# A change to a kernel

A Trainium2 kernel in raw Bass. Each change is traced through the code before it is run; then its result is given, and at the end why.

## The inputs

From the reference program:

~~~python
kernel_name = 'mk_decoder_postln_d4_seqx_r8_b44de6'
~~~

The reference program's inputs, by name, type and shape:

~~~text
x: float32 [4, 512, 128]
ctx_1024: float32 [4, 77, 128]
mask_1x1xSxS2_ik0: int32 [1, 1, 512, 77]
L0_attn_Wq: float32 [128, 128]
L0_attn_bq: float32 [128]
L0_attn_Wk: float32 [128, 128]
L0_attn_bk: float32 [128]
L0_attn_Wv: float32 [128, 128]
L0_attn_bv: float32 [128]
L0_attn_Wo: float32 [128, 128]
L0_attn_bo: float32 [128]
L0_xattn_Wk1: float32 [16, 128, 8]
L0_xattn_Wv1: float32 [16, 128, 8]
L0_xattn_Wq1: float32 [16, 128, 8]
L0_xattn_Wo1: float32 [128, 128]
L0_xattn_bo1: float32 [128]
L0_xattn_Wk2: float32 [16, 128, 8]
L0_xattn_Wv2: float32 [16, 128, 8]
L0_xattn_Wq2: float32 [16, 128, 8]
L0_xattn_Wo2: float32 [128, 128]
L0_xattn_bo2: float32 [128]
L0_xattn_Wf: float32 [128, 128]
L0_xattn_bf: float32 [128]
L0_xattn_g1: float32 [128]
L0_xattn_b1: float32 [128]
L0_xattn_g2: float32 [128]
L0_xattn_b2: float32 [128]
L0_xattn_g3: float32 [128]
L0_xattn_b3: float32 [128]
L0_ffn_w_int8: int32 [128, 128]
L0_ffn_weight_scale: float32 []
L0_ffn_bias: float32 [128]
L1_attn_Wq: float32 [128, 128]
L1_attn_bq: float32 [128]
L1_attn_Wk: float32 [128, 128]
L1_attn_bk: float32 [128]
L1_attn_Wv: float32 [128, 128]
L1_attn_bv: float32 [128]
L1_attn_Wo: float32 [128, 128]
L1_attn_bo: float32 [128]
L1_xattn_Wq: float32 [128, 128]
L1_xattn_bq: float32 [128]
L1_xattn_Wk: float32 [128, 128]
L1_xattn_bk: float32 [128]
L1_xattn_Wv: float32 [128, 128]
L1_xattn_bv: float32 [128]
L1_xattn_Wo: float32 [128, 128]
L1_xattn_bo: float32 [128]
L1_ffn_Wr: float32 [128, 8]
L1_ffn_br: float32 [8]
L1_ffn_W1: float32 [8, 128, 512]
L1_ffn_b1: float32 [8, 512]
L1_ffn_W2: float32 [8, 512, 128]
L1_ffn_b2: float32 [8, 128]
L2_attn_encoder_hidden_states: float32 [1, 256, 128]
L2_attn_scorer_logits: float32 [1, 256]
L2_attn_ln1_g: float32 [128]
L2_attn_ln1_b: float32 [128]
L2_attn_c_attn_w: float32 [128, 384]
L2_attn_c_attn_b: float32 [384]
L2_attn_attn_proj_w: float32 [128, 128]
L2_attn_attn_proj_b: float32 [128]
L2_attn_lnx_g: float32 [128]
L2_attn_lnx_b: float32 [128]
L2_attn_q_attn_w: float32 [128, 128]
L2_attn_q_attn_b: float32 [128]
L2_attn_x_kv_w: float32 [128, 256]
L2_attn_x_kv_b: float32 [256]
L2_attn_x_proj_w: float32 [128, 128]
L2_attn_x_proj_b: float32 [128]
L2_attn_ln2_g: float32 [128]
L2_attn_ln2_b: float32 [128]
L2_attn_fc_w: float32 [128, 512]
L2_attn_fc_b: float32 [512]
L2_attn_mlp_proj_w: float32 [512, 128]
L2_attn_mlp_proj_b: float32 [128]
L2_xattn_Wq: float32 [128, 128]
L2_xattn_bq: float32 [128]
L2_xattn_Wk: float32 [128, 128]
L2_xattn_bk: float32 [128]
L2_xattn_Wv: float32 [128, 128]
L2_xattn_bv: float32 [128]
L2_xattn_Wo: float32 [128, 128]
L2_xattn_bo: float32 [128]
L2_ffn_Wr: float32 [128, 16]
L2_ffn_br: float32 [16]
L2_ffn_W1: float32 [16, 128, 512]
L2_ffn_b1: float32 [16, 512]
L2_ffn_W2: float32 [16, 512, 128]
L2_ffn_b2: float32 [16, 128]
L3_attn_in_proj_weight: float32 [3072, 128]
L3_attn_in_proj_bias: float32 [3072]
L3_attn_out_proj_weight: float32 [128, 1024]
L3_attn_out_proj_bias: float32 [128]
L3_xattn_Wq: float32 [128, 128]
L3_xattn_bq: float32 [128]
L3_xattn_Wk: float32 [128, 128]
L3_xattn_bk: float32 [128]
L3_xattn_Wv: float32 [128, 128]
L3_xattn_bv: float32 [128]
L3_xattn_Wo: float32 [128, 128]
L3_xattn_bo: float32 [128]
L3_ffn_ws1: float32 [128, 128]
L3_ffn_bs1: float32 [128]
L3_ffn_ws2: float32 [128, 128]
L3_ffn_bs2: float32 [128]
L3_ffn_We1: float32 [31, 128, 128]
L3_ffn_Be1: float32 [31, 128]
L3_ffn_We2: float32 [31, 128, 128]
L3_ffn_Be2: float32 [31, 128]
L3_ffn_Wr: float32 [128, 31]
L3_ffn_br: float32 [31]
~~~

## The kernel

This version passes the check below. Parts that the changes do not touch are left out, as marked.

~~~python
from contextlib import ExitStack
import numpy as np
import concourse.bass as bass
from concourse import mybir
F32 = mybir.dt.float32
BF16 = mybir.dt.bfloat16
I32 = mybir.dt.int32
ALU = mybir.AluOpType
ACT = mybir.ActivationFunctionType
AX_X = mybir.AxisListType.X
P = 128
B, S, D = 4, 512, 128
QT = S // P
Q_SLOTS, K_SLOTS, C_SLOTS = 3, 2, 3
# ... lines 15 to 21 left out
HG = 4
MASKED = -(2.0 ** 100)
F1, FT1 = 512, 4
E1, E2, E3 = 8, 16, 32
K1, K2, K3 = 1, 2, 3
LH, LD = 16, 64
LP = LH * LD
BAND = [(kt, qt) for qt in range(QT) for kt in range(max(qt - 1, 0), min(qt + 2, QT))]
PACKED = (
    [("ident", P), ("rot", P), ("cos", S), ("sin", S), ("band", len(BAND) * P)]
    + [(f"{n}_{w}", D) for n in ("L0a", "L0s", "L0c", "L1a", "L1c", "L2s", "L2c", "L2x", "L3c")
       for w in ("wq", "wk", "wv", "wo")]
    + [(f"{n}_{w}", 1) for n in ("L0a", "L1a", "L1c", "L2s", "L2c", "L2x", "L3c") for w in ("bq", "bk")]
# ... lines 35 to 43 stand in the diff
    + [(f"{n}_bo", D) for n in ("L0a", "L0s", "L0c", "L1a", "L1c", "L2s", "L2c", "L2x", "L3c")]
    + [("bf", D), ("q8_b", D), ("mlp_b", D), ("br1", E1), ("br2", E2), ("br3", E3 - 1), ("scorer", SE)]
)
def offsets(names):
    at, out = 0, {}
# ... lines 49 to 53 left out
PACK_AT, PACK_W = offsets(PACKED)
ROW_AT, ROW_W = offsets(ROWS)
def since(eng, sem, n):
    if n > 0:
        eng.wait_ge(sem, n)
class Own:
    def __init__(self, eng, sem):
        self.eng, self.sem, self.n = eng, sem, 0
    def mark(self, ins):
        ins.then_inc(self.sem, 1)
        self.n += 1
    def wait(self):
        since(self.eng, self.sem, self.n)
class Stage:
    def __init__(self, nc, *names):
        self.nc, self.names = nc, names
    def __enter__(self):
        self.ctx = ExitStack()
        self.sems = [self.ctx.enter_context(self.nc.semaphore(n)) for n in self.names]
        self.block_ctx = ExitStack()
        self.block = self.block_ctx.enter_context(self.nc.Block())
        return self.block, *self.sems
    def __exit__(self, *e):
        self.block_ctx.__exit__(*e)
        if e[0] is None:
            numbers = sorted(s.num for s in self.sems)
            starts = [n for n in numbers if n - 1 not in numbers]
            ends = [n for n in numbers if n + 1 not in numbers]
            for first, last in zip(starts, ends):
                self.nc.gpsimd.sem_clear(range(first, last + 1))
            self.nc.all_engine_barrier()
        self.ctx.__exit__(*e)
        return False
# ... lines 87 to 89 left out
        self.masks, self.rope, self.bias, self.local, self.own_keys = masks, rope, bias, local, own_keys
        self.kn = min(nk, P)
        self.kt = (nk + P - 1) // P
        self.wide = self.kt > 1
# ... lines 94 to 116 left out
    def __init__(self, kind, u, att=None, post=None, dest=None, affine=None):
        self.kind, self.u, self.att, self.post, self.dest, self.affine = kind, u, att, post, dest, affine
# ... lines 119 to 126 left out
        self.at = []
# ... lines 128 to 157 left out
        if job.kind in ("load", "unload"):
# ... lines 159 to 185 left out
        first = 1 if job.kind == "quantized" else 0
# ... lines 187 to 225 left out
        begin = max(self.max_end, self.ready[u] + self.lead(job))
# ... lines 227 to 269 left out
        for i, (when, ends) in enumerate(self.exp_at):
# ... lines 271 to 289 left out
        before = self.before.get(job)
# ... lines 291 to 373 left out
        ring = K_SLOTS if job.att.wide else C_SLOTS
# ... lines 375 to 378 left out
        self.before, last = {}, {}
# ... lines 380 to 384 left out
        queue = sorted(self.at, key=lambda x: x[0:2])
        items = {item: self.needs(item) for _, _, item in queue}
        stream = {"max": None, "exp": None, "values": None}
        for _, _, item in queue:
# ... lines 389 to 393 left out
        self.order, self.use, self.roots = [], {}, {}
# ... lines 395 to 433 left out
def build(nc, io):
    ctx = ExitStack()
    with ctx:
        def sb(name, shape, dt=F32):
            return ctx.enter_context(nc.sbuf_tensor(name, shape, dt))
        def ps(name, shape):
            return ctx.enter_context(nc.psum_tensor(name, shape, F32))
        pack = sb("pack", [P, PACK_W])
        rows = sb("rows", [3, ROW_W], BF16)
        def col(name, a=0, b=None):
            at, width = PACK_AT[name]
            return pack[:, at + a:at + (width if b is None else b)]
        def row(name):
            at, width = ROW_AT[name]
            return rows[:, at:at + width]
        ident = col("ident")
        ones = sb("ones", [3, P], BF16)
        ident_bf = sb("ident_bf", [P, 2, P], BF16)
        masks_bf = sb("masks_bf", [P, 2, 6 * P], BF16)
        ctx_mask_q = sb("ctx_mask_q", [P, QT * SC], BF16)
# ... lines 454 to 459 stand in the diff
        hres = sb("hres", [P, B, QT, D])
# ... lines 461 to 464 left out
        work = sb("work", [P, 4, S])
# ... lines 466 to 470 left out
        o_raw = sb("o_raw", [P, S])
        probs = sb("probs", [P, 2, HG, S])
# ... lines 473 to 476 left out
        ot = sb("ot", [P, QT, D])
        oT = sb("oT", [P, S])
# ... lines 479 to 490 left out
        gates = sb("gates", [P, B, QT, 32])
        r1 = sb("r1", [P, QT])
        e_b2 = sb("e_b2", [32, 3, D])
        gatesT = work[0:32]
        experts = values[:].rearrange("p k t h e -> p (k t h e)").rearrange("p (r n) -> p r n", r=4)
        ring = experts.rearrange("p r n -> p (r n)")
# ... lines 497 to 502 left out
        hid = sb("hid", [P, FT1, S])
        psM = ps("psM", [P, 4, 512])
        psE = ps("psE", [P, 2, 512])
        psA = ps("psA", [P, 512])
        psB = ps("psB", [P, 512])
# ... lines 508 to 513 stand in the diff
            mask_k_i = work[0:SC, 1, :].bitcast(I32)
            w_q8_i = work[:, 2, 0:D].bitcast(I32)
            mask_f = hres[:].rearrange("p u t d -> p (u t d)")[:, 0:6 * P]
# ... lines 517 to 520 left out
            def _(sp):
                sp.dma_start(row_f, io["rows"]).then_inc(loads, 16)
                sp.dma_start(mask_f, io["masks"]).then_inc(loads, 16)
                sp.dma_start(mask_q_i, io["mask_q"]).then_inc(loads, 16)
                sp.dma_start(mask_k_i, io["mask_k"]).then_inc(loads, 16)
                sp.dma_start(w_q8_i, io["w_q8"]).then_inc(loads, 16)
# ... lines 527 to 532 left out
                for hb in range(2):
# ... lines 534 to 536 left out
                    for k in range(C_SLOTS):
                        sp.dma_start(kc_stack[64 * hb + R_BIAS:64 * hb + R_MAX, k],
                                     zeros_bf[:, 0:SC].unsqueeze(1).to_broadcast([3, H // 2, SC])).then_inc(zeroed, 16)
                sp.wait_ge(zeroed, 16 * 2 * (K_SLOTS + C_SLOTS))
                sp.wait_ge(halves_cast, 2)
                for both in (ident_bf, masks_bf):
                    for lo in (0, 64):
                        sp.dma_start(both[lo:lo + 64, 1, :], both[64 - lo:128 - lo, 0, :]).then_inc(rolled, 16)
                sp.wait_ge(row_parts, 1)
                sp.dma_start(rows[1:2, :], row_mid).then_inc(rolled, 16)
                sp.dma_start(rows[2:3, :], row_low).then_inc(rolled, 16)
                sp.wait_ge(rolled, 16 * 6)
                sp.wait_ge(loads, 16 * 12)
# ... lines 550 to 555 stand in the diff
                nc.gpsimd.memset(c_values[:], 0.0).then_inc(cast, 1)
                pool.wait_ge(cast, 5)
                nc.gpsimd.memset(c_values[0:SC], 1.0)
                nc.gpsimd.memset(gates[:], 1.0)
                nc.gpsimd.memset(ones[:], 1.0)
                nc.gpsimd.memset(half[:], -0.5)
            @block.scalar
            def _(act):
                act.wait_ge(loads, 16 * 12)
            @block.vector
            def _(dve):
                me = Own(dve, own)
                nc.vector.memset(values[:], 1.0)
# ... lines 569 to 574 stand in the diff
                nc.vector.tensor_scalar(ctx_mask_k[0:SC, :], mask_k_i, 0.0, MASKED, ALU.is_equal, ALU.mult)
                nc.vector.tensor_scalar(w_q8[:], w_q8_i, col("wscale"), None, ALU.mult)
# ... lines 577 to 584 left out
                dve.sem_inc(row_parts, 1)
# ... lines 586 to 598 left out
        def layer_norm(me, out, src, eps):
            n = src.shape[1]
            for t in range(n):
                last = nc.vector.bn_stats(stats[:, t, :], src[:, t, :])
                me.mark(last)
            me.wait()
            for t in range(n):
                me.mark(nc.vector.bn_aggr(mean_var[:, 0, t, :], stats[:, t, :]))
            me.wait()
            me.mark(nc.vector.tensor_scalar(var_eps[:, 0:n], mean_var[:, 0, 0:n, 1], eps, None, ALU.add))
            me.wait()
            inverse_root(me, rstd[:, 0:n], var_eps[:, 0:n])
            for t in range(n):
                me.mark(nc.vector.tensor_scalar(out[:, t, :], src[:, t, :], mean_var[:, 0, t, 0:1], rstd[:, t:t + 1],
                                                ALU.subtract, ALU.mult))
            me.wait()
        def turn(pe, out, src, n=QT):
            for t in range(n):
                last = nc.tensor.transpose(out[:, t * P:(t + 1) * P], src[:, t, :], ident)
            return last
# ... lines 619 to 634 left out
        def exp_mask(c, k):
# ... lines 636 to 639 left out
            if c.masks == "given":
                return ctx_mask_k, 0, 0, S
            return None
# ... lines 643 to 649 stand in the diff
                if c.wide:
# ... lines 651 to 655 left out
            for j in atts:
# ... lines 657 to 659 left out
                ring, like = (K_SLOTS if c.wide else C_SLOTS), [i for i in atts if i.att.wide == c.wide]
# ... lines 661 to 702 left out
            with Stage(nc, "max_scored", "max_taken", "exp_scored", "exp_taken", "pv_done", "x_full0", "x_full1",
# ... lines 704 to 956 left out
                def _(act):
                    for item in order:
# ... lines 959 to 977 left out
                        elif task == "exp":
# ... lines 979 to 985 left out
                            nc.scalar.activation(probs[0:c.kn, m % 2, heads[0]:heads[-1] + 1, q0:S],
                                                 psE[0:c.kn, n % 2, 0:len(heads) * (S - q0)].rearrange(
                                                     "p (h q) -> p h q", h=len(heads)), ACT.Exp).then_inc(exp_taken, 1)
                        elif task == "rows_evac":
                            m = job
                            both = 2 * m.job.att.set_heads
                            src, free = wait_full(act, m, "rows")
                            if m.n >= 2:
                                act.wait_ge(rows_moved[m.n % 2], plan.sets[m.n - 2].moved)
                            nc.scalar.copy(max_rows[0:both, m.n % 2, :], src[0:both, :].bitcast(BF16)[:, 0:S])\
                                .then_inc(free, 1)
                        elif task == "o_copy":
                            e = job
                            b = use[e, "values"][0]
                            act.wait_ge(pv_done, e.key0 + e.job.att.kt)
# ... lines 1001 to 1006 stand in the diff
                        elif task == "turn_evac":
                            src, free = wait_full(act, job, "turn")
                            if turn_before[job]:
                                wait_full(act, turn_before[job], "out")
                            nc.scalar.copy(oT[:], src[:, :]).then_inc(free, 1)
                        elif task == "gelu":
                            f = item[2]
                            src, free = wait_full(act, job, "hidden", f)
# ... lines 1015 to 1018 left out
                            nc.scalar.activation(hid[:, f, :], src[:, :], ACT.Gelu_apprx_tanh,
                                                 bias=col("fc_b", f, f + 1)).then_inc(free, 1)
# ... lines 1021 to 1339 left out
            def per_token(ap):
                return ap.unsqueeze(2).to_broadcast(wide)
# ... lines 1342 to 1348 left out
        def choose(me, top, lg, pr, pk, gt, per_token, iota):
# ... lines 1350 to 1355 left out
            for k in range(top):
# ... lines 1357 to 1368 left out
                else:
                    me.mark(nc.vector.tensor_tensor(lg, pk, per_token(r1[:]), ALU.mult))
                    me.wait()
                    me.mark(nc.vector.tensor_tensor(gt, gt, lg, ALU.add))
                if k < top - 1:
# ... lines 1374 to 1381 stand in the diff
            only_act = func != ACT.Relu
# ... lines 1383 to 1386 left out
            with Stage(nc, "w_loaded0", "w_loaded1", "w_loaded2", "w_loaded3", "r_full", "r_max", "r_exp", "g_ready", "b_full", "b_free", "a_full", "a_free",
# ... lines 1388 to 1390 left out
                w_loaded = [w_loaded0, w_loaded1, w_loaded2, w_loaded3]
# ... lines 1392 to 1398 left out
                def _(sp):
                    for n in range(J // per_slot):
                        since(sp, down, per_slot * (n - RING + 1))
                        sp.dma_start(experts[:, n % RING, :], io[weights][n % (n_exp // per_slot)])\
                            .then_inc(w_loaded[n % RING], 16)
                    if store is not None:
                        for u in range(B):
                            sp.wait_ge(x_done, u + 1)
                            sp.dma_start(store(u), xt[:, u:u + 1]).then_inc(stored, 16)
                        sp.wait_ge(stored, 16 * B)
# ... lines 1409 to 1412 left out
                def _(pe):
                    def up(j):
                        u = j // n_exp
                        n = j // per_slot
                        pe.wait_ge(w_loaded[n % RING], 16 * (n // RING + 1))
                        for f in range(ft):
                            n = ft * j + f
                            if only_act:
                                since(pe, act_h, n - 1)
                            elif n % 2 == 0:
                                since(pe, act_h, n // 2 - 1)
                            else:
                                since(pe, dve_h, n // 2 - 1)
                            nc.tensor.matmul(hidden_bank(n), w_of(j, True, f), xT[:, u, :], start=True, stop=True)\
                                .then_inc(h_full, 1)
                    def down_proj(j):
                        hidden_taken(pe, ft * (j + 1))
                        since(pe, taken, j - 1)
                        for t in range(QT):
                            for f in range(ft):
                                last = nc.tensor.matmul(psO[:, j % 2, t * P:(t + 1) * P],
                                                        probs[:, j % 2, f, t * P:(t + 1) * P], w_of(j, False, f),
                                                        start=f == 0, stop=f == ft - 1)
                        last.then_inc(down, 1)
# ... lines 1437 to 1458 left out
                    if store is None:
                        for u in range(B):
                            pe.wait_ge(x_done, u + 1)
                            since(pe, a_free, B + u)
                            turn(pe, psA, xt[:, u]).then_inc(a_full, 1)
                def hidden(eng, j, f):
                    u, n = j // n_exp, ft * j + f
                    e = j % n_exp
                    eng.wait_ge(h_full, n + 1)
                    if f < 2:
                        since(eng, down, j - 1)
                    return probs[:, j % 2, f, :], hidden_bank(n), col(b1, e * ft + f, e * ft + f + 1)
# ... lines 1471 to 1478 stand in the diff
                        for e in range(n_exp):
                            j = u * n_exp + e
                            for f in range(ft):
                                if only_act or (ft * j + f) % 2 == 0:
                                    out, src, bias = hidden(act, j, f)
                                    nc.scalar.activation(out, src, func, bias=bias).then_inc(act_h, 1)
                            if e == 0:
                                act.wait_ge(a_full, u + 1)
                                nc.scalar.copy(gatesT[0:n_exp, u, :], psA[0:n_exp, :]).then_inc(a_free, 1)
                    if store is None:
                        for u in range(B):
                            act.wait_ge(a_full, B + u + 1)
                            nc.scalar.copy(xT[:, u, :], psA[:]).then_inc(a_free, 1)
# ... lines 1492 to 1732 left out
                def _(pool):
                    me = Own(pool, own_pool3)
                    for item in order:
                        task, i = item[0:2]
                        if task == "add":
                            n = 4 * i + item[2]
                            pool.wait_ge(weighted, n + 1)
                            both = weighed[n % 2][:, :, 0:2, :]
                            me.mark(nc.gpsimd.tensor_tensor(both, both, weighed[n % 2][:, :, 2:4, :], ALU.add))
                            me.wait()
                            since(pool, projected, n - 2)
                            nc.gpsimd.tensor_tensor(summed[n % 3], weighed[n % 2][:, :, 0, :], weighed[n % 2][:, :, 1, :],
                                                    ALU.add).then_inc(added, 1)
                    pool.wait_ge(spread, 8 * QT)
                    nc.gpsimd.memset(q_stack[:], 1.0)
# ... lines 1748 to 1759 left out
        linear = {"linear": (col("wf"), row("bf")), "quantized": (w_q8[:], row("q8_b"))}
        segment(Plan([[
# ... lines 1762 to 1765 left out
            Job("linear", u, post="tail", dest=xt[:, u]),
# ... lines 1767 to 1774 stand in the diff
            Job("att", u, L2c, "inner2", yt[:, u], ("ln2_g", "ln2_b")),
# ... lines 1776 to 1782 stand in the diff
        ] for u in range(B)]), linear)
        moe_stage(3, E3, E3 - 1, K3, 1, ACT.Gelu, "experts3", 4, residuals=2,
                  store=lambda u: io["out"].rearrange("b (t p) d -> p b t d", p=P)[:, u:u + 1])
def kernel(**a):
# ... lines 1787 to 1796 left out
        hb, d, pr = m // 64, m // 8 % 8, m % 8
# ... lines 1798 to 1810 left out
    j = np.arange(S)
    dist = j[:, None] - j[None, :]
# ... lines 1813 to 1819 stand in the diff
    kv = a["L2_attn_x_kv_w"]
    cb, kb = a["L2_attn_c_attn_b"], a["L2_attn_x_kv_b"]
# ... lines 1822 to 1847 left out
    t["fc"] = a["L2_attn_fc_w"]
    t["fc_b"] = a["L2_attn_fc_b"].reshape(FT1, P).T
# ... lines 1850 to 1857 stand in the diff
    t["l3_bv"] = a["L3_attn_in_proj_bias"][2 * LP:].reshape(LP // P, P).T
    t["l3_bo"] = a["L3_attn_out_proj_bias"][:, None]
    r["bf"], r["q8_b"], r["mlp_b"] = a["L0_xattn_bf"], a["L0_ffn_bias"], a["L2_attn_mlp_proj_b"]
    r["br1"], r["br2"], r["br3"] = a["L1_ffn_br"], a["L2_ffn_br"], a["L3_ffn_br"]
    r["scorer"] = a["L2_attn_scorer_logits"][0]
    def experts(w1, w2):
# ... lines 1864 to 1869 stand in the diff
    mask = a["mask_1x1xSxS2_ik0"][0, 0]
    feature, local_j, head = np.arange(P)[:, None, None], np.arange(4)[None, :, None], np.arange(32)[None, None, :]
    sum_heads = (head == 2 * local_j + feature // LD).astype(f)
    arrays = {
# ... lines 1874 to 1877 left out
        "rows": np.concatenate([np.asarray(r[n], f).reshape(1, w) for n, w in ROWS], 1),
        "mask_q": mask.reshape(QT, P, SC).transpose(1, 0, 2).reshape(P, QT * SC),
# ... lines 1880 to 1887 stand in the diff
        "in_w": a["L3_attn_in_proj_weight"].T,
        "out_w": a["L3_attn_out_proj_weight"].T.reshape(LP // P, P, D).transpose(1, 0, 2),
        "sum_heads": sum_heads.reshape(P, 4 * 32),
        "spread_heads": np.tile(sum_heads.transpose(2, 1, 0), (4, 1, 1)).reshape(P, 4 * P),
# ... lines 1892 to 1894 left out
    io = {k: nc.dram_tensor(f"{k}_dram", v.shape, mybir.dt.from_np(v.dtype), kind="ExternalInput").ap()
          for k, v in arrays.items()}
    io["out"] = nc.dram_tensor("out_dram", (B, S, D), F32, kind="ExternalOutput").ap()
# ... lines 1898 to 1900 left out
~~~

## The check

Each version is built for the chip and then run in the instruction-level simulator with its race detector on. The run must end, and the outputs must be finite and agree with the reference within bounds. A version can fail by a data race, a semaphore race, a deadlock, NaN or inf, wrong values, a read of memory that it has not written, or a refusal by the build. The simulator fills memory that was never written with NaN and refuses most reads of bytes that still belong to an earlier tile.

## Change 1, to the kernel above

~~~diff
--- before.py
+++ after.py
@@ -35,9 +35,9 @@
     + [("wf", D), ("g1", 1), ("b1", 1), ("g2", D), ("b2", D), ("g3", D), ("b3", D), ("wscale", 1)]
     + [(f"{n}_{w}", 1) for n in ("ln1", "lnx", "ln2") for w in ("g", "b")]
     + [("fc", F1), ("fc_b", FT1), ("mlp", FT1 * D), ("enc", SE)]
-    + [("wr1", E1), ("wr2", E2), ("wr3", E3 - 1), ("e1_b1", E1 * FT1), ("e2_b1", E2 * FT1), ("e3_b1", E3)]
+    + [("wr1", E1), ("wr2", E2), ("wr3", E3 - 1), ("e3_b1", E3)]
     + [("l3_bq", LP // P), ("l3_bk", LP // P), ("l3_bv", LP // P), ("l3_bo", 1)]
-    + [("iota", 32)]
+    + [("iota", 48), ("ids", B * QT), ("lane", 1), ("dump1", 1), ("dump2", 1)]
 )
 ROWS = (
     [(f"{n}_bv", D) for n in ("L0a", "L1a", "L1c", "L2s", "L2c", "L2x", "L3c")]
@@ -454,6 +454,10 @@
         ctx_mask_k = sb("ctx_mask_k", [P, S], BF16)
         zeros_bf = sb("zeros_bf", [3, S], BF16)
         w_q8 = sb("w_q8", [P, D])
+        earlier_bf = sb("earlier_bf", [P, 2, P], BF16)
+        picked_bf = sb("picked_bf", [P, (B * QT + 1) * E2], BF16)
+        slot_i = sb("slot_i", [P, K2, B * QT], I32)
+        y_slot = sb("y_slot", [P, 3, 1], I32)
         xt = sb("xt", [P, B, QT, D])
         xT = sb("xT", [P, B, S])
         yt = sb("yt", [P, B, QT, D])
@@ -508,6 +512,20 @@
         psO = psM[:, 2:4, :]
         loads = ctx.enter_context(nc.semaphore("loads"))
         loads3 = ctx.enter_context(nc.semaphore("loads3"))
+        cleared = ctx.enter_context(nc.semaphore("cleared"))
+        sorted_rows = [nc.dram_tensor(f"sorted{li}", ((B * QT * top + n_exp - 1) * P, D + 2), F32, kind="Internal").ap()
+                       for li, n_exp, top in ((1, E1, K1), (2, E2, K2))]
+        CLEARS = 5
+        def clear_sorted_rows():
+            zeros = hid[:].rearrange("p a s -> p (a s)")
+            n = 0
+            for rows_of_stage in sorted_rows:
+                to = rows_of_stage.rearrange("(p r) w -> p (r w)", p=P)
+                for a in range(0, to.shape[1], FT1 * S):
+                    b = min(a + FT1 * S, to.shape[1])
+                    nc.scalar.dma_start(to[:, a:b], zeros[:, 0:b - a]).then_inc(cleared, 16)
+                    n += 1
+            assert n == CLEARS
         with Stage(nc, "cast", "zeroed", "halves_cast", "rolled", "row_parts", "own") as (
                 block, cast, zeroed, halves_cast, rolled, row_parts, own):
             mask_q_i = work[:, 0, 0:QT * SC].bitcast(I32)
@@ -550,6 +568,7 @@
             @block.gpsimd
             def _(pool):
                 nc.gpsimd.memset(zeros_bf[:], 0.0).then_inc(cast, 1)
+                nc.gpsimd.memset(hid[:], 0.0)
                 nc.gpsimd.memset(k_stack[:], 1.0).then_inc(cast, 1)
                 nc.gpsimd.memset(kc_stack[:], 1.0).then_inc(cast, 1)
                 nc.gpsimd.memset(q_stack[:], 1.0).then_inc(cast, 1)
@@ -569,6 +588,8 @@
                 me.mark(nc.vector.memset(ctx_mask_k[:], 0.0))
                 dve.wait_ge(loads, 16 * 12)
                 nc.vector.tensor_copy(ident_bf[:, 0, :], ident).then_inc(halves_cast, 1)
+                nc.vector.tensor_scalar(earlier_bf[:, 0, :], mask_f[:, 0:P], 0.0, None, ALU.is_lt)
+                nc.vector.memset(earlier_bf[:, 1, :], 1.0)
                 nc.vector.tensor_copy(masks_bf[:, 0, :], mask_f).then_inc(halves_cast, 1)
                 nc.vector.tensor_scalar(ctx_mask_q[:], mask_q_i, 0.0, MASKED, ALU.is_equal, ALU.mult)
                 me.wait()
@@ -643,7 +664,7 @@
         def flat(ap):
             return ap.rearrange("p t d -> p (t d)")
         bias_kept = [False] * K_SLOTS
-        def segment(plan, weights):
+        def segment(plan, weights, meanwhile=None):
             order, use = plan.order, plan.use
             def k_side(job):
                 c = job.att
@@ -1001,6 +1022,8 @@
                             if e.n:
                                 wait_full(act, plan.groups[e.n - 1], "gather")
                             nc.scalar.copy(o_raw[:], x_bank[b][:, :]).then_inc(x_free[b], 1)
+                            if meanwhile is not None and e.n == 0:
+                                meanwhile()
                         elif task == "turn_evac" and job.kind == "quantized":
                             src, free = wait_full(act, job, "turn")
                             nc.scalar.copy(xT[:, job.u, :], src[:, :]).then_inc(free, 1)
@@ -1374,8 +1397,373 @@
                     me.mark(nc.vector.scalar_tensor_tensor(out=pr, in0=pk, scalar=-4.0, in1=pr, op0=ALU.mult,
                                                            op1=ALU.add))
                 me.wait()
+        def routed_experts(li, n_exp, top, weights, ahead=None):
+            G = B * QT
+            NT = G * top + n_exp - 1
+            RW = D + 2
+            WIDE = 2 * FT1 * P + FT1
+            W_SLOTS, X_SLOTS, Y_SLOTS = 5, 3, 3
+            LAST_ROW = top * B * S
+            sorted_x = sorted_rows[li - 1]
+            by_token = nc.dram_tensor(f"by_token{li}", (LAST_ROW + P, D), F32, kind="Internal").ap()
+            def words(tile, a, *shape):
+                n = int(np.prod(shape))
+                names = " ".join("abc"[0:len(shape)])
+                sizes = {k: v for k, v in zip("abc", shape)}
+                return tile[:, a:a + n].rearrange(f"p ({names}) -> p {names}", **sizes)
+            probs_f = probs[:].rearrange("p a h s -> p (a h s)")
+            hid_f, work_f = (t[:].rearrange("p a s -> p (a s)") for t in (hid, work))
+            hres_f = hres[:].rearrange("p u t d -> p (u t d)")
+            ot_f = ot[:].rearrange("p t d -> p (t d)")
+            rows_of = [words(probs_f, 0, G, RW), words(ring, 0, G, RW)][0:top]
+            late = G * RW + 32
+            w_slot = [hid_f[:, 0:WIDE], work_f[:, 0:WIDE], ring[:, late:late + WIDE], ring[:, 0:WIDE],
+                      ring[:, WIDE:2 * WIDE]]
+            x_in = words(work_f, WIDE, X_SLOTS, RW)
+            hidden = words(probs_f, G * RW, 2, FT1, P)
+            x_turned = words(probs_f, G * RW + 2 * FT1 * P, 2, P)
+            y_out = words(probs_f, G * RW + 2 * FT1 * P + 2 * P, Y_SLOTS, D)
+            lg, pr = words(o_raw, 0, G, n_exp), words(o_raw, 256, G, n_exp)
+            picks = [words(ot_f, 256 * j, G, n_exp) for j in range(2)]
+            tmp, rank = words(oT, 0, G, n_exp), words(oT, 256, G, n_exp)
+            grid, chosen = words(hres_f, 0, NT, n_exp), words(hres_f, NT * n_exp, NT, n_exp)
+            at = [2 * NT * n_exp]
+            def small(n):
+                at[0] += n
+                return hres_f[:, at[0] - n:at[0]]
+            count, tiles, begin, base = (small(n_exp) for _ in range(4))
+            ends = [small(16 + n_exp) for _ in range(2)]
+            expert_f, valid, first_tile = (small(NT) for _ in range(3))
+            expert_i, keep_i, dump_i = (small(NT).bitcast(I32) for _ in range(3))
+            peak_r, sum_r, first_r = (small(G) for _ in range(3))
+            gatesT = xT[0:32]
+            gate_all = gates[:].rearrange("p u t e -> p (u t) e")[:, :, 0:n_exp]
+            wide = [P, G, n_exp]
+            table = [P, NT, n_exp]
+            def per_token(ap):
+                return ap.unsqueeze(2).to_broadcast(wide)
+            def id_of(rows_i):
+                return rows_i.bitcast(I32)[..., D + 1:D + 2]
+            with Stage(nc, "logits_full", "r_max", "r_exp", "copied", "picked", "ranked", "placeable", "placed", "listed",
+                       "g_full", "g_taken", "b_full", "b_taken", "w_loaded0", "w_loaded1", "w_loaded2", "w_loaded3",
+                       "w_loaded4", "x_loaded0", "x_loaded1", "x_loaded2", "t_full", "t_taken", "ua_full", "uv_full",
+                       "act_h", "dve_h", "down", "y_ready", "y_sent0", "y_sent1", "y_sent2", "y_back0", "y_back1",
+                       "y_back2", "y_back3", "x_done", "x_full", "x_free", "own") as (
+                           block, logits_full, r_max, r_exp, copied, picked, ranked, placeable, placed, listed,
+                           g_full, g_taken, b_full, b_taken, w_loaded0, w_loaded1, w_loaded2, w_loaded3,
+                           w_loaded4, x_loaded0, x_loaded1, x_loaded2, t_full, t_taken, ua_full, uv_full,
+                           act_h, dve_h, down, y_ready, y_sent0, y_sent1, y_sent2, y_back0, y_back1,
+                           y_back2, y_back3, x_done, x_full, x_free, own):
+                w_loaded = [w_loaded0, w_loaded1, w_loaded2, w_loaded3, w_loaded4]
+                x_loaded = [x_loaded0, x_loaded1, x_loaded2]
+                y_sent = [y_sent0, y_sent1, y_sent2]
+                y_back = [y_back0, y_back1, y_back2, y_back3]
+                def wait_loaded(eng, sems, i):
+                    eng.wait_ge(sems[i % len(sems)], 16 * (i // len(sems) + 1))
+                @block.sync
+                def _(sp):
+                    sp.wait_ge(listed, 1)
+                    for i in range(NT):
+                        e = sp.value_load(expert_i[0:1, i:i + 1], min_val=0, max_val=n_exp - 1)
+                        since(sp, down, i - W_SLOTS + 1)
+                        if i == 3:
+                            sp.wait_ge(placed, 16 * G * top)
+                        sp.dma_start(w_slot[i % W_SLOTS], io[weights][bass.ds(e, 1)].rearrange("o p w -> p (o w)"))\
+                            .then_inc(w_loaded[i % W_SLOTS], 16)
+                        if i == 2:
+                            sp.wait_ge(placed, 16 * G * top)
+                        for n in (range(3) if i == 2 else (i,) if i > 2 else ()):
+                            since(sp, t_full, n - X_SLOTS + 1)
+                            since(sp, y_ready, n - X_SLOTS + 1)
+                            sp.dma_start(x_in[:, n % X_SLOTS], sorted_x[n * P:(n + 1) * P, :])\
+                                .then_inc(x_loaded[n % X_SLOTS], 16)
+                    sp.wait_ge(b_taken, B)
+                    for i in range(NT - Y_SLOTS, NT):
+                        wait_loaded(sp, y_sent, i)
+                    for u in range(B):
+                        for j in range(top):
+                            first = j * B * S + u * S
+                            to = hres[:, u] if j == 0 else xT[:, u].rearrange("p (t d) -> p t d", d=D)
+                            sp.dma_start(to, by_token[first:first + S, :].rearrange("(t p) d -> p t d", p=P))\
+                                .then_inc(y_back[u], 16)
+                @block.tensor
+                def _(pe):
+                    out = psA[:, 0:G * n_exp]
+                    nc.tensor.matmul(out.rearrange("p (g e) -> p g e", e=n_exp), ones[0:3, :],
+                                     row(f"br{li}").unsqueeze(1).to_broadcast([3, G, n_exp]), start=True, stop=False)
+                    for g in range(G):
+                        last = nc.tensor.matmul(out[:, g * n_exp:(g + 1) * n_exp],
+                                                xT[:, g // QT, g % QT * P:(g % QT + 1) * P], col(f"wr{li}"),
+                                                start=False, stop=g == G - 1)
+                    last.then_inc(logits_full, 1)
+                    pe.wait_ge(picked, 1)
+                    out = psB[:, 0:(G + 1) * n_exp]
+                    nc.tensor.matmul(out, earlier_bf[:, 0, :], picked_bf[:, 0:(G + 1) * n_exp], start=True, stop=False)
+                    for g in range(G):
+                        last = nc.tensor.matmul(
+                            out[:, (g + 1) * n_exp:(G + 1) * n_exp].rearrange("p (g e) -> p g e", e=n_exp),
+                            earlier_bf[:, 1, :],
+                            picked_bf[:, g * n_exp:(g + 1) * n_exp].unsqueeze(1).to_broadcast([P, G - g, n_exp]),
+                            start=False, stop=g == G - 1)
+                    last.then_inc(ranked, 1)
+                    pe.wait_ge(picked, 2)
+                    for u in range(B):
+                        for t in range(QT):
+                            last = nc.tensor.transpose(psM[0:n_exp, u, t * P:(t + 1) * P], gates[:, u, t, 0:n_exp], ident)
+                        last.then_inc(g_full, 1)
+                    for u in range(B):
+                        pe.wait_ge(g_taken, u + 1)
+                        since(pe, b_taken, u - 1)
+                        for t in range(QT):
+                            last = nc.tensor.matmul(psE[:, u % 2, t * P:(t + 1) * P], gatesT[0:n_exp, u, t * P:(t + 1) * P],
+                                                    e_b2[0:n_exp, li - 1, :], start=True, stop=True)
+                        last.then_inc(b_full, 1)
+                    def turned(i):
+                        wait_loaded(pe, x_loaded, i)
+                        since(pe, t_taken, i - 1)
+                        nc.tensor.transpose(psE[:, i % 2, 0:P], x_in[:, i % X_SLOTS, 0:D], ident).then_inc(t_full, 1)
+                    def up(i):
+                        wait_loaded(pe, w_loaded, i)
+                        pe.wait_ge(t_taken, i + 1)
+                        since(pe, act_h, i - 1)
+                        since(pe, dve_h, i - 1)
+                        w = w_slot[i % W_SLOTS]
+                        for f in range(FT1):
+                            last = nc.tensor.matmul(psM[:, 2 * (i % 2) + f // 2, f % 2 * P:(f % 2 + 1) * P],
+                                                    w[:, f * P:(f + 1) * P], x_turned[:, i % 2], start=True, stop=True)
+                            if f == 1:
+                                last.then_inc(ua_full, 1)
+                        last.then_inc(uv_full, 1)
+                    def down_proj(i):
+                        pe.wait_ge(act_h, i + 1)
+                        pe.wait_ge(dve_h, i + 1)
+                        since(pe, y_ready, i - 1)
+                        w = w_slot[i % W_SLOTS]
+                        out = (psA, psB)[i % 2][:, 0:D]
+                        for f in range(FT1):
+                            last = nc.tensor.matmul(out, hidden[:, i % 2, f, :], w[:, (FT1 + f) * P:(FT1 + f + 1) * P],
+                                                    start=f == 0, stop=f == FT1 - 1)
+                        last.then_inc(down, 1)
+                    pe.wait_ge(b_taken, B)
+                    pe.wait_ge(placeable, 1)
+                    turned(0)
+                    turned(1)
+                    up(0)
+                    for i in range(NT):
+                        if i + 2 < NT:
+                            turned(i + 2)
+                        if i + 1 < NT:
+                            up(i + 1)
+                        down_proj(i)
+                    for u in range(B):
+                        pe.wait_ge(x_done, u + 1)
+                        since(pe, x_free, u - 1)
+                        turn(pe, psE[:, u % 2, :], xt[:, u]).then_inc(x_full, 1)
+                @block.scalar
+                def _(act):
+                    for j in range(top):
+                        nc.scalar.copy(rows_of[j][:, :, 0:D], xt[:].rearrange("p u t d -> p (u t) d")).then_inc(copied, 1)
+                    act.wait_ge(r_max, 1)
+                    nc.scalar.activation(lg, lg, ACT.Exp).then_inc(r_exp, 1)
+                    act.wait_ge(logits_full, 1)
+                    for u in range(B):
+                        act.wait_ge(g_full, u + 1)
+                        nc.scalar.copy(gatesT[0:n_exp, u, :], psM[0:n_exp, u, :]).then_inc(g_taken, 1)
+                    if ahead is not None:
+                        ahead()
+                    def turned(i):
+                        act.wait_ge(t_full, i + 1)
+                        since(act, uv_full, i - 1)
+                        nc.scalar.copy(x_turned[:, i % 2], psE[:, i % 2, 0:P]).then_inc(t_taken, 1)
+                    turned(0)
+                    for i in range(NT):
+                        if i + 1 < NT:
+                            turned(i + 1)
+                        act.wait_ge(ua_full, i + 1)
+                        since(act, down, i - 1)
+                        for f in range(2):
+                            last = nc.scalar.activation(hidden[:, i % 2, f, :], psM[:, 2 * (i % 2), f * P:(f + 1) * P],
+                                                        ACT.Relu, bias=w_slot[i % W_SLOTS][:, 2 * FT1 * P + f:2 * FT1 * P + f + 1])
+                        last.then_inc(act_h, 1)
+                    for u in range(B):
+                        act.wait_ge(x_full, u + 1)
+                        nc.scalar.copy(xT[:, u, :], psE[:, u % 2, :]).then_inc(x_free, 1)
+                @block.vector
+                def _(dve):
+                    me = Own(dve, own)
+                    for j in range(top):
+                        nc.vector.tensor_scalar(id_of(rows_of[j]).rearrange("p g o -> p (g o)"), col("ids"),
+                                                float(j * B * S), None, ALU.add)
+                    for pad in ends:
+                        nc.vector.memset(pad, 0.0)
+                    me.mark(nc.vector.memset(picked_bf[:, G * n_exp:(G + 1) * n_exp], 0.0))
+                    dve.wait_ge(logits_full, 1)
+                    src = psA[:, 0:G * n_exp].rearrange("p (g e) -> p g e", e=n_exp)
+                    iota = col("iota", 0, n_exp).unsqueeze(1).to_broadcast(wide)
+                    me.mark(nc.vector.tensor_reduce(peak_r, src, AX_X, ALU.max))
+                    me.wait()
+                    me.mark(nc.vector.tensor_tensor(lg, src, per_token(peak_r), ALU.subtract))
+                    me.wait()
+                    dve.sem_inc(r_max, 1)
+                    dve.wait_ge(r_exp, 1)
+                    me.mark(nc.vector.tensor_reduce(sum_r, lg, AX_X, ALU.add))
+                    me.wait()
+                    me.mark(nc.vector.reciprocal(sum_r, sum_r))
+                    me.wait()
+                    me.mark(nc.vector.tensor_tensor(pr, lg, per_token(sum_r), ALU.mult))
+                    me.wait()
+                    for j in range(top):
+                        gate = rows_of[j][:, :, D]
+                        me.mark(nc.vector.tensor_reduce(gate, pr, AX_X, ALU.max))
+                        me.wait()
+                        me.mark(nc.vector.tensor_tensor(tmp, pr, per_token(gate), ALU.not_equal))
+                        me.wait()
+                        me.mark(nc.vector.scalar_tensor_tensor(out=tmp, in0=tmp, scalar=64.0, in1=iota, op0=ALU.mult,
+                                                               op1=ALU.add))
+                        me.wait()
+                        me.mark(nc.vector.tensor_reduce(first_r, tmp, AX_X, ALU.min))
+                        me.wait()
+                        me.mark(nc.vector.tensor_tensor(picks[j], iota, per_token(first_r), ALU.is_equal))
+                        me.wait()
+                        if j < top - 1:
+                            me.mark(nc.vector.scalar_tensor_tensor(out=pr, in0=picks[j], scalar=-4.0, in1=pr, op0=ALU.mult,
+                                                                   op1=ALU.add))
+                            me.wait()
+                    both = picked_bf[:, 0:G * n_exp].rearrange("p (g e) -> p g e", e=n_exp)
+                    if top == 1:
+                        me.mark(nc.vector.tensor_copy(both, picks[0]))
+                    else:
+                        me.mark(nc.vector.tensor_tensor(both, picks[0], picks[1], ALU.add))
+                    me.wait()
+                    dve.sem_inc(picked, 1)
+                    me.mark(nc.vector.tensor_tensor(gate_all, picks[0], per_token(rows_of[0][:, :, D]), ALU.mult))
+                    if top == 2:
+                        me.mark(nc.vector.tensor_tensor(tmp, picks[1], per_token(rows_of[1][:, :, D]), ALU.mult))
+                        me.wait()
+                        me.mark(nc.vector.tensor_tensor(gate_all, gate_all, tmp, ALU.add))
+                    me.wait()
+                    dve.sem_inc(picked, 1)
+                    dve.wait_ge(ranked, 1)
+                    within = psB[:, 0:G * n_exp].rearrange("p (g e) -> p g e", e=n_exp)
+                    me.mark(nc.vector.tensor_copy(count, psB[:, G * n_exp:(G + 1) * n_exp]))
+                    me.wait()
+                    me.mark(nc.vector.tensor_scalar(tiles, count, P / 2 - 0.5, 1.0 / P, ALU.add, ALU.mult))
+                    me.wait()
+                    me.mark(nc.vector.tensor_scalar(tiles, tiles, 12582912.0, None, ALU.add))
+                    me.wait()
+                    me.mark(nc.vector.tensor_scalar(tiles, tiles, -12582912.0, None, ALU.add))
+                    me.wait()
+                    me.mark(nc.vector.tensor_copy(ends[0][:, 16:16 + n_exp], tiles))
+                    me.wait()
+                    a, b, s = ends[0], ends[1], 1
+                    while s < n_exp:
+                        me.mark(nc.vector.tensor_tensor(b[:, 16:16 + n_exp], a[:, 16:16 + n_exp],
+                                                        a[:, 16 - s:16 - s + n_exp], ALU.add))
+                        me.wait()
+                        a, b, s = b, a, 2 * s
+                    end = a[:, 16:16 + n_exp]
+                    me.mark(nc.vector.tensor_tensor(begin, end, tiles, ALU.subtract))
+                    me.wait()
+                    me.mark(nc.vector.tensor_scalar(base, begin, float(P), None, ALU.mult))
+                    me.wait()
+                    me.mark(nc.vector.tensor_tensor(rank, within, base.unsqueeze(1).to_broadcast(wide), ALU.add))
+                    me.wait()
+                    for j in range(top):
+                        me.mark(nc.vector.tensor_tensor(tmp, picks[j], rank, ALU.mult))
+                        me.wait()
+                        me.mark(nc.vector.tensor_reduce(first_r, tmp, AX_X, ALU.add))
+                        me.wait()
+                        me.mark(nc.vector.tensor_copy(slot_i[:, j, :], first_r))
+                        me.wait()
+                        dve.sem_inc(placeable, 1)
+                    tile_no = col("iota", 0, NT)
+                    me.mark(nc.vector.tensor_tensor(grid, end.unsqueeze(1).to_broadcast(table),
+                                                    tile_no.unsqueeze(2).to_broadcast(table), ALU.is_le))
+                    me.wait()
+                    me.mark(nc.vector.tensor_reduce(expert_f, grid, AX_X, ALU.add))
+                    me.wait()
+                    me.mark(nc.vector.tensor_scalar(expert_f, expert_f, float(n_exp - 1), None, ALU.min))
+                    me.wait()
+                    me.mark(nc.vector.tensor_copy(expert_i, expert_f))
+                    me.wait()
+                    dve.sem_inc(listed, 1)
+                    me.mark(nc.vector.tensor_tensor(chosen, col("iota", 0, n_exp).unsqueeze(1).to_broadcast(table),
+                                                    expert_f.unsqueeze(2).to_broadcast(table), ALU.is_equal))
+                    me.wait()
+                    me.mark(nc.vector.tensor_tensor(grid, chosen, count.unsqueeze(1).to_broadcast(table), ALU.mult))
+                    me.wait()
+                    me.mark(nc.vector.tensor_reduce(valid, grid, AX_X, ALU.add))
+                    me.wait()
+                    me.mark(nc.vector.tensor_tensor(grid, chosen, begin.unsqueeze(1).to_broadcast(table), ALU.mult))
+                    me.wait()
+                    me.mark(nc.vector.tensor_reduce(first_tile, grid, AX_X, ALU.add))
+                    me.wait()
+                    me.mark(nc.vector.tensor_tensor(first_tile, first_tile, tile_no, ALU.subtract))
+                    me.wait()
+                    me.mark(nc.vector.scalar_tensor_tensor(out=valid, in0=first_tile, scalar=float(P), in1=valid,
+                                                           op0=ALU.mult, op1=ALU.add))
+                    me.wait()
+                    me.mark(nc.vector.tensor_scalar(valid, valid, col("lane"), None, ALU.is_gt))
+                    me.wait()
+                    nc.vector.tensor_scalar(keep_i, valid, -1.0, None, ALU.mult)
+                    me.mark(nc.vector.tensor_scalar(dump_i, valid, 1.0, col(f"dump{top}"), ALU.subtract, ALU.mult))
+                    me.wait()
+                    for u in range(B):
+                        dve.wait_ge(b_full, u + 1)
+                        nc.vector.tensor_tensor(flat(yt[:, u]), psE[:, u % 2, :], flat(xt[:, u]), ALU.add)\
+                            .then_inc(b_taken, 1)
+                    def finished(i):
+                        dve.wait_ge(down, i + 1)
+                        if i >= Y_SLOTS:
+                            wait_loaded(dve, y_sent, i - Y_SLOTS)
+                        x_row = x_in[:, i % X_SLOTS]
+                        to = y_slot[:, i % Y_SLOTS, :]
+                        me.mark(nc.vector.tensor_tensor(to, x_row.bitcast(I32)[:, D + 1:D + 2], keep_i[:, i:i + 1],
+                                                        ALU.bitwise_and))
+                        nc.vector.tensor_scalar(y_out[:, i % Y_SLOTS], (psA, psB)[i % 2][:, 0:D], x_row[:, D:D + 1],
+                                                None, ALU.mult)
+                        me.wait()
+                        me.mark(nc.vector.tensor_tensor(to, to, dump_i[:, i:i + 1], ALU.bitwise_or))
+                        me.wait()
+                        dve.sem_inc(y_ready, 1)
+                    for i in range(NT):
+                        dve.wait_ge(uv_full, i + 1)
+                        since(dve, down, i - 1)
+                        for f in range(2, FT1):
+                            last = nc.vector.tensor_scalar(hidden[:, i % 2, f, :],
+                                                           psM[:, 2 * (i % 2) + 1, (f - 2) * P:(f - 1) * P],
+                                                           w_slot[i % W_SLOTS][:, 2 * FT1 * P + f:2 * FT1 * P + f + 1], 0.0,
+                                                           ALU.add, ALU.max)
+                        last.then_inc(dve_h, 1)
+                        if i >= 1:
+                            finished(i - 1)
+                    finished(NT - 1)
+                    for u in range(B):
+                        dve.wait_ge(y_back[u], 16 * top)
+                        me.mark(nc.vector.tensor_tensor(flat(hres[:, u]), flat(hres[:, u]), flat(yt[:, u]), ALU.add))
+                        me.wait()
+                        if top == 2:
+                            me.mark(nc.vector.tensor_tensor(flat(hres[:, u]), flat(hres[:, u]), xT[:, u, :], ALU.add))
+                            me.wait()
+                        layer_norm(me, xt[:, u], hres[:, u], 1e-5)
+                        dve.sem_inc(x_done, 1)
+                @block.gpsimd
+                def _(pool):
+                    pool.wait_ge(cleared, 16 * CLEARS)
+                    pool.wait_ge(copied, top)
+                    for j in range(top):
+                        pool.wait_ge(placeable, j + 1)
+                        for g in range(G):
+                            nc.gpsimd.indirect_dma_start(
+                                sorted_x, bass.IndirectOffsetOnAxis(ap=slot_i[:, j, g:g + 1], axis=0),
+                                rows_of[j][:, g, :], None).then_inc(placed, 16)
+                    for i in range(NT):
+                        pool.wait_ge(y_ready, i + 1)
+                        nc.gpsimd.indirect_dma_start(
+                            by_token, bass.IndirectOffsetOnAxis(ap=y_slot[:, i % Y_SLOTS, :], axis=0),
+                            y_out[:, i % Y_SLOTS], None).then_inc(y_sent[i % Y_SLOTS], 16)
         def moe_stage(li, n_exp, n_routed, top, ft, func, weights, per_slot, store=None,
-                      residuals=1, ahead=None):
+                      residuals=1):
             b1 = f"e{li}_b1"
             J = B * n_exp
             RING = 4
@@ -1471,8 +1859,6 @@
                 @block.scalar
                 def _(act):
                     for u in range(B):
-                        if u == 1 and ahead is not None:
-                            ahead()
                         act.wait_ge(r_max, u + 1)
                         nc.scalar.activation(logits[:, :, 0:n_routed], logits[:, :, 0:n_routed], ACT.Exp)\
                             .then_inc(r_exp, 1)
@@ -1767,8 +2153,8 @@
             Job("quantized", u, post="std", dest=xt[:, u]),
             Job("att", u, L1a, "std", xt[:, u]),
             Job("att", u, L1c, "std", xt[:, u]),
-        ] for u in range(B)]), linear)
-        moe_stage(1, E1, E1, K1, FT1, ACT.Relu, "experts1", 1)
+        ] for u in range(B)]), linear, meanwhile=clear_sorted_rows)
+        routed_experts(1, E1, K1, "experts1")
         segment(Plan([[
             Job("norm", u, post="norm", dest=yt[:, u], affine=("ln1_g", "ln1_b")),
             Job("att", u, L2s, "inner", yt[:, u], ("lnx_g", "lnx_b")),
@@ -1776,7 +2162,7 @@
             Job("mlp", u, post="mlp", dest=xt[:, u]),
             Job("att", u, L2x, "std", xt[:, u]),
         ] for u in range(B)]), linear)
-        moe_stage(2, E2, E2, K2, FT1, ACT.Relu, "experts2", 1, ahead=load_group_weights)
+        routed_experts(2, E2, K2, "experts2", ahead=load_group_weights)
         group_attention()
         segment(Plan([[
             Job("att", u, L3c, "std", xt[:, u]),
@@ -1813,7 +2199,7 @@
     local = np.where(np.abs(dist) <= 3, np.exp(-dist.astype(f) ** 2 / f(2.0 * 0.4 ** 2)), 0.0).astype(f)
     local = (1.0 - 0.6) * (local / (local.sum(-1, keepdims=True) + 1e-10))
     t["band"] = np.concatenate([local[q * P:(q + 1) * P, k * P:(k + 1) * P].T for k, q in BAND], 1)
-    t["iota"] = np.tile(np.arange(32), (P, 1))
+    t["iota"] = np.tile(np.arange(48), (P, 1))
     def heads(w):
         return w.transpose(1, 0, 2).reshape(D, D)
     c = a["L2_attn_c_attn_w"]
@@ -1850,8 +2236,9 @@
     t["mlp"] = a["L2_attn_mlp_proj_w"].reshape(FT1, P, D).transpose(1, 0, 2).reshape(P, FT1 * D)
     t["enc"] = a["L2_attn_encoder_hidden_states"][0].T
     t["wr1"], t["wr2"], t["wr3"] = a["L1_ffn_Wr"], a["L2_ffn_Wr"], a["L3_ffn_Wr"]
-    t["e1_b1"] = a["L1_ffn_b1"].reshape(E1 * FT1, P).T
-    t["e2_b1"] = a["L2_ffn_b1"].reshape(E2 * FT1, P).T
+    t["lane"] = np.arange(P)[:, None]
+    t["ids"] = t["lane"] + P * np.arange(B * QT)[None, :]
+    t["dump1"], t["dump2"] = -(B * S + t["lane"]), -(2 * B * S + t["lane"])
     t["e3_b1"] = np.concatenate([a["L3_ffn_Be1"], a["L3_ffn_bs1"][None]]).T
     t["l3_bq"] = a["L3_attn_in_proj_bias"][0:LP].reshape(LP // P, P).T
     t["l3_bk"] = a["L3_attn_in_proj_bias"][LP:2 * LP].reshape(LP // P, P).T
@@ -1864,6 +2251,8 @@
         n, _, hidden = w1.shape
         w2 = w2.reshape(n, hidden // P, P, D).transpose(0, 2, 1, 3).reshape(n, P, hidden)
         return np.concatenate([w1, w2], 2)
+    def with_bias(w, b1):
+        return np.concatenate([w, b1.reshape(len(w), -1, P).transpose(0, 2, 1)], 2)
     e_b2 = np.zeros((32, 3, D), f)
     e_b2[0:E1, 0], e_b2[0:E2, 1] = a["L1_ffn_b2"], a["L2_ffn_b2"]
     e_b2[0:E3, 2] = np.concatenate([a["L3_ffn_Be2"], a["L3_ffn_bs2"][None]])
@@ -1880,8 +2269,8 @@
         "mask_k": mask.T,
         "w_q8": a["L0_ffn_w_int8"].T,
         "e_b2": e_b2,
-        "experts1": experts(a["L1_ffn_W1"], a["L1_ffn_W2"]),
-        "experts2": experts(a["L2_ffn_W1"], a["L2_ffn_W2"]),
+        "experts1": with_bias(experts(a["L1_ffn_W1"], a["L1_ffn_W2"]), a["L1_ffn_b1"]),
+        "experts2": with_bias(experts(a["L2_ffn_W1"], a["L2_ffn_W2"]), a["L2_ffn_b1"]),
         "experts3": np.concatenate([experts(a["L3_ffn_We1"], a["L3_ffn_We2"]),
                                     experts(a["L3_ffn_ws1"][None], a["L3_ffn_ws2"][None])])
         .reshape(E3 // 4, 4, P, 2 * P).transpose(0, 2, 1, 3).reshape(E3 // 4, P, 8 * P),
~~~

### Trace

1. The hunks in order.
 - Packed columns: `e1_b1` and `e2_b1` go, `iota` grows to 48, and `ids`, `lane`, `dump1`, `dump2` arrive.
 - New tiles: `earlier_bf`, `picked_bf`, `slot_i`, `y_slot`.
 - New semaphore `cleared`, DRAM `sorted_rows`, and `clear_sorted_rows`, which reads `hid`.
 - Setup: pool zeroes `hid`; vector fills `earlier_bf`.
 - `segment` takes `meanwhile`, called on the scalar stream at `e.n == 0`.
 - `routed_experts`: a new stage using all PSUM banks, `hid`, `work`, `ring`, `probs`, `hres`, `xT` and 40 semaphores.
 - `moe_stage` loses `ahead`; stages 1 and 2 call `routed_experts`.
 - Host: biases are appended to the expert weights.

2. Space. `pack` changes by -96+16+19 = -61 words (-244 B). The tiles add 512+544+128+12 = 1196 B. Growth is 952 B per partition, and the total cannot be formed.

3. Host names. `ids`, `lane`, `dump1`, `dump2` and `iota` are all set with matching widths. `with_bias` gives 1024+4 = 1028 columns, equal to WIDE. `moe_stage` now runs only with li=3, so `col("e3_b1")` is still there.

4. Clear sizes. Stage 1: NT = 16+7 = 23, 23·130 = 2990 columns, two pieces of at most 2048. Stage 2: NT = 32+15 = 47, 6110 columns, three pieces. Five equals `CLEARS`. The zeroing memset of `hid` precedes the setup stage's barrier, and the clear reads follow it.

5. Overlays for top=2. `probs` is 4096: 2080+1024+256+384 = 3744. `work` is 2048: 1028+390 = 1418. `hres` is 2048: 1504+64+64+282+48 = 1962. In `ring`, rows_of[1] ends at 2080, slot 2 begins at 2112 and ends at 3140, and slots 3 and 4 cover 0..2056. Do slots 3 and 4 overwrite rows_of[1] during its scatter? `if i == 3: sp.wait_ge(placed, 16 * G * top)` comes first, so they do not.

6. Routing arithmetic. `psB` is opened by one matmul over (G+1)·n_exp columns, at most 272, inside one bank. Tiles are round((count+63.5)/128): 0→0, 1→1, 128→1, 129→2. Scan pads of 16 zeros cover shifts up to 8. Invalid lanes get `id & 0 | dump`; dump is at most LAST_ROW+127, inside `LAST_ROW + P` rows. Indices and values agree.

7. PSUM reuse. `psA` logits are read by vector before `picked`; down_proj(0) comes later. `psB` is read into `count` and `rank` before `placeable`, and the tensor engine has `pe.wait_ge(placeable, 1)`. `psM` transposes are evacuated before `b_taken` reaches B. For tile i, `since(pe, act_h, i - 1)` and the same on `dve_h` cover tile i-2. Scalar reads the even bank after `ua_full` while matmuls fill the next bank, so those banks are disjoint.

8. Main loop. i=0: up(0) follows turned(0) and turned(1). Middle, i=10: `turned(12)` needs x 12, which needs `y_ready` ≥ 10, hence finished(9). Vector runs finished(9) after tile 10's relu, which needs up(10); that was issued before down_proj(9). No cycle appears. i=46: no turned or up remains, and finished(46) closes. Weight slot i waits `down` ≥ i-4, so tile i-5 is done. x slot n waits `t_full` and `y_ready` ≥ n-2, covering n-3.

9. Tail. `wait_loaded(sp, y_sent, i)` for the last three tiles covers every earlier y transfer on those semaphores. Then `hres` and `xT` are refilled. Scratch in `hres` (keep_i, dump_i) was last read before `y_ready` reached NT. `b_taken` protects `gatesT` in `xT`.

10. Does anything order the clear reads of `hid` with the first weight write? The reads are `nc.scalar.dma_start(to[:, a:b], zeros[:, 0:b - a]).then_inc(cleared, 16)`, asynchronous transfers started in the first segment. The write is stage 1, i=0: `w_slot[0]` is `hid_f[:, 0:WIDE]`, after only `sp.wait_ge(listed, 1)`; `since(sp, down, -4)` is empty.

11. `listed` comes from vector, whose chain is `logits_full`, `r_exp`, `ranked`. None descends from `cleared`. The only waiter is pool: `pool.wait_ge(cleared, 16 * CLEARS)`. Its results reach sync through `placed`, first waited on after weight 2 has been issued. So weight 0 can be issued before `cleared` completes.

12. Does the stage boundary close this? `Stage.__exit__` ends the block, clears its own semaphores and calls `all_engine_barrier`. `cleared` belongs to no Stage, and no printed line waits on it there. By the Trainium skill's DMA engines page, the ordering available is the completion semaphore, and issue on a queue is not completion. The five transfers can still be reading `hid` columns 0..1027 after the barrier. This is an unordered read and write of SBUF. In practice the segment is long, so overlap in time is unlikely, but the ordering is absent.

13. Are dump rows shared? Consecutive partly empty or wholly empty tiles scatter to `LAST_ROW + lane`. `finished(i)` waits only for the transfer of i-3, so transfers i and i-1 can be in flight together and both write the same dump rows. The same DMA page says transfers through one engine are not ordered. No read uses these rows, so values are safe, but the two DRAM writes are unordered.

14. `load_group_weights` now runs beside uses of `hid`, `ring` and `work`; its destinations are left out. The 47 unrolled `value_load` calls may press on registers; the Trainium skill does not say.

15. Weighing. Values, deadlock and semaphore counts close. Two unordered pairs remain: the clear reads of `hid` against weight load 0, met first, and the dump-row writes. Neither would alter values on a likely schedule, so a pass remains possible if the detector judges by actual time or treats one queue as ordered. The forecast is a data race on `hid` at the first weight load of stage 1.

Verdict before the run: it fails with a data race (chance of passing: 45 in 100).

### Result

The version failed with a data race.

~~~text
RaceCondition: Single-core race (core 0)
WRITE(hid) without proper synchronization with prior op READ(hid) that updates cleared to 64, but this WRITE only waited on cleared >= 0. Both are SDMA packets (numbered per (queue, engine) ring, over the whole run, in the order their producers registered them): prior is packets on HWDGE queue of Activation (qActDynamicHW) engines 0,1,2,3,4,5,6,7,8,9,10,11,12,13,14,15 (#3 on engine 0); current is packets on HWDGE queue of SP (qSPDynamicHW) engines 0,1,2,3,4,5,6,7,8,9,10,11,12,13,14,15 (#636 on engine 0): different DMA queues, and nothing but a waited semaphore orders packets across queues. Rem [cut]
Prior Instruction I-8119 : ACT DMACopy out=[dt.float32@sorted2_set+2048:[[6110, 128], [1, 2048]]] in=[dt.float32@hid_set:[[2048, 128], [1, 2048]]] queue=qActDynamicHW mode=Copy oob_is_err=True cce_op=AluOpType.bypass single_packet=False ant_dge_precooked=True  update:S[cleared]+=16
Current Instruction I-15425 :  SP DMACopy out=[dt.float32@hid_set:[[2048, 128], [1, 1028]], R64[SP_bcreg0_lo:SP_bcreg0_hi]] in=[dt.float32@experts1_dram_set:R[SP_tmp_15423][[1028, 128], [1, 1028]], R64[SP_bcreg0_lo:SP_bcreg0_hi]] queue=qSPDynamicHW mode=Copy oob_is_err=True cce_op=AluOpType.bypass single_packet=False ant_dge_precooked=True  update:S[w_loaded0]+=16
~~~

## Trying a fix

Step 10 found it: prior READ(hid), raising `cleared` to 64, is the fourth clear; current WRITE(hid) loads experts1 into `w_slot[0]`, having waited for 0. Sync must wait for all five. Step 13's unordered dump-row scatters are mended too. The message is cut at "Rem".

~~~diff
--- before.py
+++ after.py
@@ -1463,4 +1463,5 @@
                 @block.sync
                 def _(sp):
+                    sp.wait_ge(cleared, 16 * CLEARS)
                     sp.wait_ge(listed, 1)
                     for i in range(NT):
@@ -1760,4 +1761,6 @@
                     for i in range(NT):
                         pool.wait_ge(y_ready, i + 1)
+                        if i > 0:
+                            wait_loaded(pool, y_sent, i - 1)
                         nc.gpsimd.indirect_dma_start(
                             by_token, bass.IndirectOffsetOnAxis(ap=y_slot[:, i % Y_SLOTS, :], axis=0),
~~~

Waiting for 80 on `cleared` completes all five reads before sync writes `hid`. That semaphore is never cleared, so stage 2 passes the wait too. The pool wait completes scatter i - 1 before scatter i reuses dump rows; no earlier transfer needs a later one, so neither wait adds a cycle. Space is unchanged. The main risk is a hidden second fault, likely around `load_group_weights`, whose destinations are left out. Chance of passing: 66 in 100.

The patched version stopped with an error in the simulator.

~~~text
RuntimeError: Attempt to update semaphore #172 w_loaded0 but it's being used by a software dma
~~~

### A second try, on top of the first

The first try's race is gone: the new stop names #172 `w_loaded0`, held by a software DMA, a fault hidden before. Both scatters in `routed_experts` are issued by `nc.gpsimd.indirect_dma_start`, so they are software DMAs. They raise `placed` and the three `y_sent`, which `Stage` allocates, clears at exit and releases. A later Stage, likely with another name order or another free list, gets #172 as a `w_loaded0` that a sync-issued hardware DMA raises. The change put the software DMAs on those recycled semaphores. `sem_clear` evidently does not end the association. The repair must keep semaphores of software DMAs away from other users: four per routed stage, eight in all, allocated in `ctx` beside `cleared`. One set per stage starts at zero, so every printed count stays.

~~~diff
--- before.py
+++ after.py
@@ -514,4 +514,6 @@
         loads3 = ctx.enter_context(nc.semaphore("loads3"))
         cleared = ctx.enter_context(nc.semaphore("cleared"))
+        scatter_sems = {li: [ctx.enter_context(nc.semaphore(f"{n}_{li}"))
+                             for n in ("placed", "y_sent0", "y_sent1", "y_sent2")] for li in (1, 2)}
         sorted_rows = [nc.dram_tensor(f"sorted{li}", ((B * QT * top + n_exp - 1) * P, D + 2), F32, kind="Internal").ap()
                        for li, n_exp, top in ((1, E1, K1), (2, E2, K2))]
@@ -1445,17 +1447,17 @@
             def id_of(rows_i):
                 return rows_i.bitcast(I32)[..., D + 1:D + 2]
-            with Stage(nc, "logits_full", "r_max", "r_exp", "copied", "picked", "ranked", "placeable", "placed", "listed",
+            with Stage(nc, "logits_full", "r_max", "r_exp", "copied", "picked", "ranked", "placeable", "listed",
                        "g_full", "g_taken", "b_full", "b_taken", "w_loaded0", "w_loaded1", "w_loaded2", "w_loaded3",
                        "w_loaded4", "x_loaded0", "x_loaded1", "x_loaded2", "t_full", "t_taken", "ua_full", "uv_full",
-                       "act_h", "dve_h", "down", "y_ready", "y_sent0", "y_sent1", "y_sent2", "y_back0", "y_back1",
+                       "act_h", "dve_h", "down", "y_ready", "y_back0", "y_back1",
                        "y_back2", "y_back3", "x_done", "x_full", "x_free", "own") as (
-                           block, logits_full, r_max, r_exp, copied, picked, ranked, placeable, placed, listed,
+                           block, logits_full, r_max, r_exp, copied, picked, ranked, placeable, listed,
                            g_full, g_taken, b_full, b_taken, w_loaded0, w_loaded1, w_loaded2, w_loaded3,
                            w_loaded4, x_loaded0, x_loaded1, x_loaded2, t_full, t_taken, ua_full, uv_full,
-                           act_h, dve_h, down, y_ready, y_sent0, y_sent1, y_sent2, y_back0, y_back1,
+                           act_h, dve_h, down, y_ready, y_back0, y_back1,
                            y_back2, y_back3, x_done, x_full, x_free, own):
                 w_loaded = [w_loaded0, w_loaded1, w_loaded2, w_loaded3, w_loaded4]
                 x_loaded = [x_loaded0, x_loaded1, x_loaded2]
-                y_sent = [y_sent0, y_sent1, y_sent2]
+                placed, *y_sent = scatter_sems[li]
                 y_back = [y_back0, y_back1, y_back2, y_back3]
                 def wait_loaded(eng, sems, i):
~~~

No Stage can now receive a number that a scatter has raised, so the refused update cannot recur from these two loops. Each routed stage still starts its four counts at zero and waits for the same values. Persistent semaphores rise by eight while a routed Stage falls from 40 to 36, so the peak may grow by eight in other stages, well likely within the limit. Software DMAs on left-out lines, or a third hidden fault later in the run, remain the risk. Chance of passing: 72 in 100.

The patched version passed the check.

The run confirms both repairs together, not on a chip. With the second patch the refusal is gone, but "evidently does not end the association" is inference. `Stage` is printed, but it takes its numbers from `nc.semaphore`, whose code is not, so which earlier raise held #172 was guessed. The refusal is the simulator's; no run shows whether a chip would object to that reuse. The pool wait adds more order than needed: only dump rows collide, yet it gives up overlap between all scatters. No run tested it alone. Distinct dump rows per tile would keep the overlap.

## Why change 1 failed

The deciding rule is the first message's own: "nothing but a waited semaphore orders packets across queues". The Trainium skill's DMA engines page agrees that the completion semaphore is the available ordering. Before the change, no printed DMA read `hid`, and the expert weights went into `experts`, so no such wait was needed.

The runs showed a second fault. The simulator refuses an update by another user to a semaphore that a software DMA has taken. A DMA issued from GpSimd is a software one, so while its semaphore is held by a software DMA it has to be kept apart from those that sync's hardware DMAs raise. The same page asks for a dedicated semaphore. Before the change, no printed scatter used a Stage semaphore.

On a chip the overlap on `hid` is equally unordered, but by the code it would only put weights into rows meant to be zero (not run). Real slots are scattered over after gpsimd's own `cleared` wait. Padding rows get their id masked by `keep_i` and go to dump rows that nobody reads. Only the checker objects to this pair.

The trace in hindsight. Steps 10 to 12 decided the first fault, with the right pair and missing wait. Step 12's "The five transfers can still be reading `hid` columns 0..1027" holds for the five taken together, not for each: the second piece is 2990 - 2048 = 942 columns and reads only 0..941, while each of the other four covers all 1028.

The first result settles step 15's doubt whether the detector "judges by actual time": it goes by waited semaphores. Step 15 also let "semaphore counts" close, but no step asked which kind of DMA had raised a semaphore before it was reused, and the first try's run stopped there.

Step 13's shared dump rows were never reported by a run. The patched version orders them by a wait for scatter i - 1. Step 14 rested on left-out lines (`load_group_weights`) and a guess about registers; the patched version passed with both as they were.

To carry over. When a change starts DMA reads of a buffer in one stage and another queue overwrites that buffer in a later stage, look for a wait on those reads' completion semaphore on the path of the overwriting queue itself. A wait on a third engine covers it only if a semaphore or a barrier carries that wait to the overwriting queue before the overwrite is issued; an engine barrier alone does not cover reads started by `nc.scalar.dma_start`, as here. When a change adds software DMAs, check also that their semaphores are not handed on to other users.
